# A change to a kernel

A Trainium2 kernel in raw Bass. Each change is traced through the code before it is run; then its result is given, and at the end why.

## The inputs

From the reference program:

~~~python
kernel_name = 'mk_adaln_ffn_d1_seqx_r8_f84b39'
~~~

The reference program's inputs, by name, type and shape:

~~~text
x: float32 [16, 128, 256]
cond_1024: float32 [16, 128]
L0_cond_W3: float32 [128, 256]
L0_cond_b3: float32 [256]
L0_cond_W2: float32 [256, 256]
L0_cond_b2: float32 [256]
L0_ffn_w1: float32 [1024, 256]
L0_ffn_w2: float32 [256, 1024]
~~~

## The kernel

This version passes the check below.

~~~python
import concourse.bass as bass
from concourse import mybir
from contextlib import ExitStack
def adaln_bit_ffn_kernel(
    nc: bass.Bass,
    x: bass.AP,
    cond: bass.AP,
    cond_w3: bass.AP,
    cond_b3: bass.AP,
    cond_w2: bass.AP,
    cond_b2: bass.AP,
    ffn_w1: bass.AP,
    ffn_w2: bass.AP,
    out: bass.AP,
):
    fp32 = mybir.dt.float32
    bf16 = mybir.dt.bfloat16
    fp16 = mybir.dt.float16
    ALU = mybir.AluOpType
    ACT = mybir.ActivationFunctionType
    AX = mybir.AxisListType
    B, N, D = x.shape
    Q = cond.shape[1]
    H = ffn_w1.shape[0]
    P = 128
    C = D // P
    K = H // P
    KH = K // 2
    HH = H // 2
    W = H * D
    EPS = 1e-5
    QMAX = 127.0
    Y_BASE = 128.0
    G_BASE = 1536.0
    W_BASE = 1.5 * 2.0 ** 23
    H_BANK = 512
    U = 2
    PAIRS = B // U
    Y_LAG, YT_LAG = 2, 4
    XT_SLOTS = 3
    G_LAG, O_LAG = 3, 4
    G_SLOTS, O_SLOTS = 4, 2
    B_PEEL = 4
    LAST = (B - 1) % G_SLOTS
    W_TOTAL_AT = [4, 6]
    WARM_UP = 8
    X_LOADS = [(0, 2), (2, 4), (4, 6), (6, 8), (8, 12), (12, B)]
    ctx = ExitStack()
    with ctx:
        def sb(name, shape, dt):
            return ctx.enter_context(nc.sbuf_tensor(name, shape, dt))
        def sem(name):
            return ctx.enter_context(nc.semaphore(name))
        x_sb = sb("x_sb", [P, B, D], fp32)
        cond_sb = sb("cond_sb", [B + C, Q], fp32)
        condT = sb("condT", [Q, B + C], fp32)
        cw3 = sb("cw3", [Q, D], fp32)
        cw2 = sb("cw2", [P, C, D], fp32)
        cb2 = sb("cb2", [P, D], fp32)
        w1_f = sb("w1_f", [P, K * D], fp32)
        w2_f = sb("w2_f", [P, C * H], fp32)
        w1_q = sb("w1_q", [P, K, D], bf16)
        w2_q = sb("w2_q", [P, C, H], bf16)
        w1T = sb("w1T", [P, C, H], bf16)
        w2T = sb("w2T", [P, K, D], bf16)
        abs_scratch = sb("abs_scratch", [P, 2, K * D], fp32)
        ident = sb("ident", [P, P], fp32)
        ident_bf = sb("ident_bf", [P, P], bf16)
        ident_h = sb("ident_h", [P, P], fp16)
        ones = sb("ones", [P, P], fp32)
        minus_base = sb("minus_base", [P, 1], fp32)
        q = sb("q", [P, B, C], fp32)
        n_q = sb("n_q", [P, B, C], fp32)
        x_sum = sb("x_sum", [P, 2, U, C], fp32)
        x_sum_q = sb("x_sum_q", [P, 2, U, C], fp32)
        w_rows = sb("w_rows", [P, 2], fp32)
        w_mean = sb("w_mean", [P, 2], fp32)
        w_neg = sb("w_neg", [P, 2], fp32)
        w_inv = sb("w_inv", [P, 2], fp32)
        xxT = sb("xxT", [P, XT_SLOTS, U, C, N], fp32)
        y = sb("y", [P, 2, U, D], fp32)
        y_max = sb("y_max", [P, 2, U], fp32)
        y_step = sb("y_step", [P, B], fp32)
        y_inv = sb("y_inv", [P, 2, U], fp32)
        yq = sb("yq", [P, 2, U, D], bf16)
        yqT = sb("yqT", [P, C, B * N], bf16)
        h_scale = sb("h_scale", [P, B], fp32)
        g = sb("g", [P, G_SLOTS, H], fp32)
        g_max = sb("g_max", [P, G_SLOTS], fp32)
        g_step = sb("g_step", [P, G_SLOTS], fp32)
        g_inv = sb("g_inv", [P, G_SLOTS], fp32)
        o_scale = sb("o_scale", [P, B], fp32)
        gq = sb("gq", [P, G_SLOTS, H], fp16)
        half_max = sb("half_max", [P, 2], fp32)
        gqT = sb("gqT", [P, G_SLOTS, K, N], bf16)
        banks = ctx.enter_context(nc.psum_tensor("banks", [P, 8, H_BANK], fp32))
        xT_ps = [banks[:, s, :].rearrange("p (u c n) -> p u c n", u=U, c=C) for s in (0, 1)]
        y_ps = [banks[:, s, :].rearrange("p (u d) -> p u d", u=U) for s in (2, 3)]
        yqT_ps = [banks[:, s, 0:U * D // 2].bitcast(bf16) for s in (4, 5)]
        w1T_ps = [banks[:, s, :].bitcast(bf16) for s in (6, 7)]
        w2T_ps = [banks[:, s, :].bitcast(bf16) for s in (2, 3)]
        small_ps = banks[:, 7, :]
        h_ps = [banks[:, 6:8, :], banks[:, 0:2, :]]
        gT_ps = [banks[:, s, :].bitcast(fp16) for s in (4, 5)]
        o_ps = [banks[:, s, 0:D] for s in (2, 3)]
        x_in = [sem(f"x_in{n}") for n in range(len(X_LOADS))]
        cond_in, cw3_in, cw2_in, cb2_in = (sem(n) for n in ("cond_in", "cw3_in", "cw2_in", "cb2_in"))
        w1_in, w2_in, stored = sem("w1_in"), sem("w2_in"), sem("stored")
        zeroed, ident_ok, ident16_ok, ones_ok = (sem(n) for n in ("zeroed", "ident_ok", "ident16_ok", "ones_ok"))
        condT_ps_ok, condT_ok, q_ps_ok, q_ok, n_q_ok = (
            sem(n) for n in ("condT_ps_ok", "condT_ok", "q_ps_ok", "q_ok", "n_q_ok"))
        w_rows_ok = [sem("w1_rows_ok"), sem("w2_rows_ok")]
        w_total_ok, w_mean_ok, w_inv_ok, w_clip_ok, w_based_ok = (
            sem(n) for n in ("w_total_ok", "w_mean_ok", "w_inv_ok", "w_clip_ok", "w_based_ok"))
        w_q_ok, wT_ps_ok, wT_act, wT_dve = (sem(n) for n in ("w_q_ok", "wT_ps_ok", "wT_act", "wT_dve"))
        xT_ps_ok, x_sum_ok, x_sum_q_ok, xxT_ok = (sem(n) for n in ("xT_ps_ok", "x_sum_ok", "x_sum_q_ok", "xxT_ok"))
        y_ps_ok, y_ok = sem("y_ps_ok"), sem("y_ok")
        y_step_ok, y_inv_ok, yq_ok, yqT_ps_ok, yqT_ok, h_scale_ok = (
            sem(n) for n in ("y_step_ok", "y_inv_ok", "yq_ok", "yqT_ps_ok", "yqT_ok", "h_scale_ok"))
        h_ok, g_ok, g_max_ok, g_step_ok, g_inv_ok, gq_ok = (
            sem(n) for n in ("h_ok", "g_ok", "g_max_ok", "g_step_ok", "g_inv_ok", "gq_ok"))
        gT_ps_ok, gqT_ok = sem("gT_ps_ok"), sem("gqT_ok")
        h_half_ok, g_half_ok, half_max_ok, gq_half_ok, gT_half_ok, gqT_half_ok = (
            sem(n) for n in ("h_half_ok", "g_half_ok", "half_max_ok", "gq_half_ok", "gT_half_ok", "gqT_half_ok"))
        o_scale_ok, o_ps_ok, o_ok = sem("o_scale_ok"), sem("o_ps_ok"), sem("o_ok")
        waited = sem("waited")
        block = ctx.enter_context(nc.Block())
        def wait_apart(eng, s, value):
            eng.wait_ge(s, value)
            eng.sem_inc(waited, 1)
        def store_one(eng, t):
            eng.wait_ge(o_ok, O_SLOTS + t + 1)
            eng.dma_start(out[t:t + 1].rearrange("b n d -> n b d"), x_sb[:, t:t + 1, :]).then_inc(stored, 16)
        def early(t, n):
            return isinstance(t, int) and t < n
        @block.sync
        def _(sp):
            def load_x(n):
                a, b = X_LOADS[n]
                sp.dma_start(x_sb[:, a:b, :], x[a:b].rearrange("b n d -> n b d")).then_inc(x_in[n], 16)
            load_x(0)
            sp.dma_start(cw3[:, :], cond_w3).then_inc(cw3_in, 16)
            load_x(1)
            load_x(2)
            load_x(3)
            sp.dma_start(w1_f[:, :].rearrange("p (k d) -> p k d", k=K),
                         ffn_w1.rearrange("(k p) d -> p k d", p=P)).then_inc(w1_in, 16)
            load_x(4)
            sp.dma_start(w2_f[:, :].rearrange("p (c h) -> p c h", c=C),
                         ffn_w2.rearrange("(c p) h -> p c h", p=P)).then_inc(w2_in, 16)
            load_x(5)
            with sp.Fori(0, B - B_PEEL - (U - 1), U) as t:
                sp.wait_ge(o_ok, O_SLOTS + t + U)
                sp.dma_start(out[bass.ds(t, U)].rearrange("b n d -> n b d"),
                             x_sb[:, bass.ds(t, U), :]).then_inc(stored, 16)
            for t in range(B - B_PEEL, B, 2):
                store_one(sp, t)
            sp.wait_ge(stored, 16 * ((B - B_PEEL) // U + B_PEEL))
        @block.gpsimd
        def _(pool):
            nc.gpsimd.memset(ident[:, :], 0.0).then_inc(zeroed, 1)
            pool.wait_ge(zeroed, 1)
            nc.gpsimd.affine_select(out=ident[:, :], in_=ident[:, :], compare_op=ALU.not_equal, fill=1.0,
                                    base=0, pattern=[[-1, P]], channel_multiplier=1).then_inc(ident_ok, 1)
            def y_integers(p):
                pool.wait_ge(y_inv_ok, p + 1)
                if p >= 2:
                    pool.wait_ge(yqT_ps_ok, p - 1)
                for u in range(U):
                    last = nc.gpsimd.tensor_scalar(yq[:, p % 2, u, :], y[:, p % 2, u, :], y_inv[:, p % 2, u:u + 1],
                                                   Y_BASE, ALU.mult, ALU.add)
                last.then_inc(yq_ok, 1)
            def w_based(n, w_f):
                pool.wait_ge(w_clip_ok, n + 1)
                nc.gpsimd.tensor_scalar(w_f[:, :], w_f[:, :], w_inv[:, n:n + 1], W_BASE,
                                        ALU.mult, ALU.add).then_inc(w_based_ok, 1)
            def w_integers(n, w_f, w_q):
                pool.wait_ge(w_based_ok, n + 1)
                nc.gpsimd.tensor_scalar(w_q, w_f[:, :], -W_BASE, 1.0, ALU.add, ALU.mult).then_inc(w_q_ok, 1)
            def g_integers(t, s):
                pool.wait_ge(g_inv_ok, t + 1)
                if not early(t, G_SLOTS):
                    wait_apart(pool, gT_ps_ok, t + 1 - G_SLOTS)
                nc.gpsimd.tensor_scalar(gq[:, s, :], g[:, s, :], g_inv[:, s:s + 1], G_BASE,
                                        ALU.mult, ALU.add).then_inc(gq_ok, 1)
            y_integers(0)
            y_integers(1)
            w_based(0, w1_f)
            y_integers(2)
            w_integers(0, w1_f, w1_q[:, :, :].rearrange("p k d -> p (k d)"))
            y_integers(3)
            w_based(1, w2_f)
            y_integers(4)
            w_integers(1, w2_f, w2_q[:, :, :].rearrange("p c h -> p (c h)"))
            y_integers(5)
            y_integers(6)
            g_integers(0, 0)
            y_integers(7)
            for t in range(1, B_PEEL):
                g_integers(t, t)
            with pool.Fori(B_PEEL, B - B_PEEL - 3, G_SLOTS) as i:
                for u in range(G_SLOTS):
                    g_integers(i + u, u)
            for t in range(B - B_PEEL, B - 1):
                g_integers(t, t % G_SLOTS)
            pool.wait_ge(g_inv_ok, B)
            pool.wait_ge(gT_ps_ok, B - G_SLOTS)
            nc.gpsimd.tensor_scalar(gq[:, LAST, HH:H], g[:, LAST, HH:H], g_inv[:, LAST:LAST + 1], G_BASE,
                                    ALU.mult, ALU.add).then_inc(gq_ok, 1)
        @block.scalar
        def _(act):
            act.dma_start(cond_sb[0:B, :], cond).then_inc(cond_in, 16)
            act.dma_start(cond_sb[B:B + C, :], cond_b3.rearrange("(c d) -> c d", c=C)).then_inc(cond_in, 16)
            act.dma_start(cw2[:, :, :], cond_w2.rearrange("(c p) e -> p c e", p=P)).then_inc(cw2_in, 16)
            act.dma_start(cb2[:, :], cond_b2.rearrange("(o e) -> o e", o=1).broadcast_to([P, D])).then_inc(cb2_in, 16)
            nc.scalar.preload_act_table(ACT.Gelu_apprx_tanh)
            def scaled_x(p):
                act.wait_ge(x_sum_q_ok, p + 1)
                if p == 0:
                    act.wait_ge(n_q_ok, 1)
                if p >= XT_SLOTS:
                    act.wait_ge(y_ps_ok, p + 1 - XT_SLOTS)
                for u in range(U):
                    for c in range(C):
                        last = nc.scalar.activation(xxT[:, p % XT_SLOTS, u, c, :], xT_ps[p % 2][:, u, c, :], ACT.Identity,
                                                    scale=n_q[:, U * p + u, c:c + 1], bias=x_sum_q[:, p % 2, u, c:c + 1])
                    last.then_inc(xxT_ok, 1)
            def turned_y(p):
                act.wait_ge(yqT_ps_ok, p + 1)
                nc.scalar.activation(
                    yqT[:, :, U * p * N:U * (p + 1) * N].rearrange("p c (u n) -> p u c n", u=U),
                    yqT_ps[p % 2].rearrange("p (u c n) -> p u c n", u=U, c=C),
                    ACT.Relu, bias=minus_base[:, :]).then_inc(yqT_ok, 1)
            def w_abs(n, w_f, w_in):
                act.wait_ge(w_in, 16)
                nc.scalar.activation(abs_scratch[:, n, :], w_f[:, :], ACT.Abs,
                                     accum_out=w_rows[:, n:n + 1]).then_inc(w_rows_ok[n], 1)
            def w_turned(n, wT_part, wT_ps):
                act.wait_ge(wT_ps_ok, n + 1)
                nc.scalar.copy(wT_part, wT_ps[0]).then_inc(wT_act, 1)
            for j in range(PAIRS):
                if j == 3:
                    w_abs(0, w1_f, w1_in)
                if j == PAIRS - 1:
                    w_turned(0, w1T[:, 0, :], w1T_ps)
                scaled_x(j)
                if j == 4:
                    w_abs(1, w2_f, w2_in)
                if j >= YT_LAG:
                    turned_y(j - YT_LAG)
            def gelu(t, s):
                act.wait_ge(h_ok, t + 1)
                if not early(t, G_SLOTS):
                    act.wait_ge(gq_ok, t + 1 - G_SLOTS)
                nc.scalar.activation(g[:, s, :], h_ps[s % 2].rearrange("p b n -> p (b n)"), ACT.Gelu_apprx_tanh,
                                     scale=h_scale[:, bass.ds(t, 1)]).then_inc(g_ok, 1)
            def turned_g(t, s):
                act.wait_ge(gT_ps_ok, t + 1)
                nc.scalar.activation(gqT[:, s, :, :].rearrange("p k n -> p (k n)"), gT_ps[s % 2], ACT.Copy,
                                     bias=-G_BASE).then_inc(gqT_ok, 1)
            act.wait_ge(h_scale_ok, 1)
            gelu(0, 0)
            turned_y(PAIRS - 4)
            gelu(1, 1)
            turned_y(PAIRS - 3)
            turned_y(PAIRS - 2)
            gelu(2, 2)
            w_turned(1, w2T[:, 0:KH, :].rearrange("p k d -> p (k d)"), w2T_ps)
            turned_y(PAIRS - 1)
            turned_g(0, 0)
            gelu(3, 3)
            act.wait_ge(h_scale_ok, 2)
            with act.Fori(B_PEEL, B - B_PEEL - 3, G_SLOTS) as i:
                for u in range(G_SLOTS):
                    turned_g(i + u - G_LAG, (u - G_LAG) % G_SLOTS)
                    gelu(i + u, u)
            for i in range(B - B_PEEL, B - 1):
                turned_g(i - G_LAG, (i - G_LAG) % G_SLOTS)
                gelu(i, i % G_SLOTS)
            turned_g(B - 1 - G_LAG, (B - 1 - G_LAG) % G_SLOTS)
            act.wait_ge(h_half_ok, 1)
            act.wait_ge(gq_ok, B - G_SLOTS)
            nc.scalar.activation(g[:, LAST, 0:HH], h_ps[LAST % 2][:, 0, :], ACT.Gelu_apprx_tanh,
                                 scale=h_scale[:, B - 1:B]).then_inc(g_half_ok, 1)
            act.wait_ge(h_ok, B)
            nc.scalar.activation(g[:, LAST, HH:H], h_ps[LAST % 2][:, 1, :], ACT.Gelu_apprx_tanh,
                                 scale=h_scale[:, B - 1:B]).then_inc(g_ok, 1)
            for t in range(B - G_LAG, B - 1):
                turned_g(t, t % G_SLOTS)
            act.wait_ge(gT_half_ok, 1)
            nc.scalar.activation(gqT[:, LAST, 0:KH, :].rearrange("p k n -> p (k n)"), gT_ps[1][:, 0:HH], ACT.Copy,
                                 bias=-G_BASE).then_inc(gqT_half_ok, 1)
            for t in range(B - B_PEEL + 1, B, 2):
                store_one(act, t)
        @block.vector
        def _(dve):
            nc.vector.memset(ones[:, :], 1.0).then_inc(ones_ok, 1)
            nc.vector.memset(minus_base[:, :], -Y_BASE)
            dve.wait_ge(ident_ok, 1)
            nc.vector.tensor_copy(ident_bf[:, :], ident[:, :]).then_inc(ident16_ok, 1)
            nc.vector.tensor_copy(ident_h[:, :], ident[:, :]).then_inc(ident16_ok, 1)
            def sums_of_x(p):
                dve.wait_ge(xT_ps_ok, p + 1)
                if p >= 2:
                    dve.wait_ge(x_sum_q_ok, p - 1)
                nc.vector.tensor_reduce(x_sum[:, p % 2], xT_ps[p % 2], AX.X, ALU.add).then_inc(x_sum_ok, 1)
            def sums_times_q(p):
                dve.wait_ge(x_sum_ok, p + 1)
                if p >= 2:
                    dve.wait_ge(xxT_ok, U * (p - 1))
                nc.vector.tensor_tensor(out=x_sum_q[:, p % 2], in0=x_sum[:, p % 2], in1=q[:, U * p:U * (p + 1), :],
                                        op=ALU.mult).then_inc(x_sum_q_ok, 1)
            dve.wait_ge(condT_ps_ok, 1)
            nc.vector.tensor_copy(condT[:, :], small_ps[:, 0:B + C]).then_inc(condT_ok, 1)
            sums_of_x(0)
            dve.wait_ge(condT_ok, 1)
            dve.wait_ge(q_ps_ok, 1)
            for c in range(C):
                nc.vector.tensor_scalar(q[:, :, c], small_ps[:, (c + 2) * B:(c + 3) * B], condT[:, B + c:B + c + 1], 0.0,
                                        ALU.add, ALU.max).then_inc(q_ok, 1)
            dve.wait_ge(q_ok, C)
            nc.vector.tensor_scalar(n_q[:, :, :], q[:, :, :], float(N), None, ALU.mult).then_inc(n_q_ok, 1)
            sums_times_q(0)
            def y_and_scale(p):
                s = p % 2
                dve.wait_ge(y_ps_ok, p + 1)
                if p >= 2:
                    dve.wait_ge(yq_ok, p - 1)
                for u in range(U):
                    nc.vector.tensor_tensor_reduce(out=y[:, s, u, :], in0=y_ps[s][:, u, :], in1=cb2[:, :], scale=1.0,
                                                   scalar=EPS, op0=ALU.add, op1=ALU.max,
                                                   accum_out=y_max[:, s, u:u + 1]).then_inc(y_ok, 1)
                dve.wait_ge(y_ok, U * (p + 1))
                nc.vector.tensor_scalar(y_step[:, U * p:U * (p + 1)], y_max[:, s, :], 1.0 / QMAX, None,
                                        ALU.mult).then_inc(y_step_ok, 1)
                dve.wait_ge(y_step_ok, p + 1)
                nc.vector.reciprocal(y_inv[:, s, :], y_step[:, U * p:U * (p + 1)]).then_inc(y_inv_ok, 1)
            def w_scale_and_clip(n, w_f):
                dve.wait_ge(w_total_ok, n + 1)
                nc.vector.tensor_scalar(w_mean[:, n:n + 1], small_ps[:, 4 * B + n:4 * B + n + 1], 1.0 / W, EPS,
                                        ALU.mult, ALU.max).then_inc(w_mean_ok, 1)
                dve.wait_ge(w_mean_ok, n + 1)
                nc.vector.tensor_scalar(w_neg[:, n:n + 1], w_mean[:, n:n + 1], -1.0, None, ALU.mult)
                nc.vector.reciprocal(w_inv[:, n:n + 1], w_mean[:, n:n + 1]).then_inc(w_inv_ok, 1)
                dve.wait_ge(w_inv_ok, n + 1)
                nc.vector.tensor_scalar(w_f[:, :], w_f[:, :], w_mean[:, n:n + 1], w_neg[:, n:n + 1],
                                        ALU.min, ALU.max).then_inc(w_clip_ok, 1)
            def w_turned(n, wT_part, wT_ps):
                dve.wait_ge(wT_ps_ok, n + 1)
                nc.vector.tensor_copy(wT_part, wT_ps[1]).then_inc(wT_dve, 1)
            def scale_of_h(a, b):
                dve.wait_ge(y_step_ok, b)
                nc.vector.tensor_scalar(h_scale[:, U * a:U * b], y_step[:, U * a:U * b], w_mean[:, 0:1], None,
                                        ALU.mult).then_inc(h_scale_ok, 1)
            dve.sem_inc(o_ok, O_SLOTS)
            for j in range(1, PAIRS):
                if j == PAIRS - 1:
                    w_turned(0, w1T[:, 1, :], w1T_ps)
                sums_of_x(j)
                sums_times_q(j)
                if j in W_TOTAL_AT:
                    w_scale_and_clip(W_TOTAL_AT.index(j), [w1_f, w2_f][W_TOTAL_AT.index(j)])
                if j == PAIRS - 1:
                    scale_of_h(0, PAIRS - 3)
                if j == Y_LAG:
                    dve.wait_ge(cb2_in, 16)
                if j >= Y_LAG:
                    y_and_scale(j - Y_LAG)
            def g_largest(t, s):
                dve.wait_ge(g_ok, t + 1)
                nc.vector.tensor_reduce(g_max[:, s:s + 1], g[:, s, :], AX.X, ALU.max,
                                        apply_absolute_value=True).then_inc(g_max_ok, 1)
            def g_scale(t, s):
                dve.wait_ge(g_max_ok, t + 1)
                nc.vector.tensor_scalar(g_step[:, s:s + 1], g_max[:, s:s + 1], EPS, 1.0 / QMAX,
                                        ALU.max, ALU.mult).then_inc(g_step_ok, 1)
                dve.wait_ge(g_step_ok, t + 1)
                nc.vector.reciprocal(g_inv[:, s:s + 1], g_step[:, s:s + 1]).then_inc(g_inv_ok, 1)
                nc.vector.tensor_scalar(o_scale[:, bass.ds(t, 1)], g_step[:, s:s + 1], w_mean[:, 1:2], None,
                                        ALU.mult).then_inc(o_scale_ok, 1)
            def output(t, s):
                dve.wait_ge(o_ps_ok, t + 1)
                dve.wait_ge(o_scale_ok, t + 1)
                x_t = x_sb[:, bass.ds(t, 1), :].rearrange("p b d -> p (b d)")
                nc.vector.scalar_tensor_tensor(out=x_t, in0=o_ps[s % O_SLOTS], scalar=o_scale[:, bass.ds(t, 1)],
                                               in1=x_t, op0=ALU.mult, op1=ALU.add).then_inc(o_ok, 1)
            y_and_scale(PAIRS - 2)
            for i in range(B_PEEL):
                g_largest(i, i)
                g_scale(i, i)
                if i == 0:
                    y_and_scale(PAIRS - 1)
                    scale_of_h(PAIRS - 3, PAIRS)
                if i == 1:
                    w_turned(1, w2T[:, KH:K, :].rearrange("p k d -> p (k d)"), w2T_ps)
            with dve.Fori(B_PEEL, B - B_PEEL - 3, G_SLOTS) as i:
                for u in range(G_SLOTS):
                    g_largest(i + u, u)
                    output(i + u - O_LAG, u)
                    g_scale(i + u, u)
            for i in range(B - B_PEEL, B - 1):
                g_largest(i, i % G_SLOTS)
                output(i - O_LAG, i % G_SLOTS)
                g_scale(i, i % G_SLOTS)
            dve.wait_ge(g_half_ok, 1)
            nc.vector.tensor_reduce(half_max[:, 0:1], g[:, LAST, 0:HH], AX.X, ALU.max,
                                    apply_absolute_value=True).then_inc(half_max_ok, 1)
            dve.wait_ge(g_ok, B)
            nc.vector.tensor_reduce(half_max[:, 1:2], g[:, LAST, HH:H], AX.X, ALU.max,
                                    apply_absolute_value=True).then_inc(half_max_ok, 1)
            output(B - 1 - O_LAG, LAST)
            dve.wait_ge(half_max_ok, 2)
            nc.vector.tensor_tensor(out=g_max[:, LAST:LAST + 1], in0=half_max[:, 0:1], in1=half_max[:, 1:2],
                                    op=ALU.max).then_inc(g_max_ok, 1)
            g_scale(B - 1, LAST)
            dve.wait_ge(g_inv_ok, B)
            dve.wait_ge(gT_ps_ok, B - G_SLOTS)
            nc.vector.tensor_scalar(gq[:, LAST, 0:HH], g[:, LAST, 0:HH], g_inv[:, LAST:LAST + 1], G_BASE,
                                    ALU.mult, ALU.add).then_inc(gq_half_ok, 1)
            for t in range(B - O_LAG, B - 2):
                output(t, t % G_SLOTS)
            dve.wait_ge(gT_ps_ok, B)
            nc.vector.tensor_scalar(gqT[:, LAST, KH:K, :].rearrange("p k n -> p (k n)"), gT_ps[0][:, 0:HH], -G_BASE,
                                    None, ALU.add).then_inc(gqT_ok, 1)
            for t in range(B - 2, B):
                output(t, t % G_SLOTS)
        @block.tensor
        def _(pe):
            def turn_x(p):
                for n, (a, b) in enumerate(X_LOADS):
                    if a == U * p:
                        pe.wait_ge(x_in[n], 16)
                if p >= 2:
                    pe.wait_ge(xxT_ok, U * (p - 1))
                for u in range(U):
                    for c in range(C):
                        last = nc.tensor.transpose(xT_ps[p % 2][:, u, c, :], x_sb[:, U * p + u, c * P:(c + 1) * P],
                                                   ident[:, :])
                last.then_inc(xT_ps_ok, 1)
            def y_product(p, tiles=range(U)):
                if p >= 2:
                    pe.wait_ge(y_ok, U * (p - 1))
                for u in tiles:
                    pe.wait_ge(xxT_ok, U * p + u + 1)
                    for c in range(C):
                        last = nc.tensor.matmul(y_ps[p % 2][:, u, :], xxT[:, p % XT_SLOTS, u, c, :], cw2[:, c, :],
                                                start=c == 0, stop=c == C - 1)
                if U - 1 in tiles:
                    last.then_inc(y_ps_ok, 1)
            def turn_y(p):
                pe.wait_ge(yq_ok, p + 1)
                if p >= 2:
                    pe.wait_ge(yqT_ok, p - 1)
                for u in range(U):
                    for c in range(C):
                        at = (u * C + c) * N
                        last = nc.tensor.transpose(yqT_ps[p % 2][:, at:at + N], yq[:, p % 2, u, c * P:(c + 1) * P],
                                                   ident_bf[:, :])
                last.then_inc(yqT_ps_ok, 1)
            def w_total(n):
                pe.wait_ge(w_rows_ok[n], 1)
                if n == 0:
                    pe.wait_ge(q_ok, C)
                if n == 1:
                    pe.wait_ge(w_mean_ok, 1)
                nc.tensor.matmul(small_ps[:, 4 * B + n:4 * B + n + 1], ones[:, :], w_rows[:, n:n + 1],
                                 start=True, stop=True).then_inc(w_total_ok, 1)
            def turn_w1():
                pe.wait_ge(w_q_ok, 1)
                pe.wait_ge(w_mean_ok, 2)
                for c in range(C):
                    for k in range(K):
                        last = nc.tensor.transpose(w1T_ps[c][:, k * P:(k + 1) * P], w1_q[:, k, c * P:(c + 1) * P],
                                                   ident_bf[:, :])
                last.then_inc(wT_ps_ok, 1)
            def turn_w2():
                pe.wait_ge(w_q_ok, 2)
                pe.wait_ge(y_ok, B)
                for k in range(K):
                    for c in range(C):
                        at = (k % KH) * D + c * P
                        last = nc.tensor.transpose(w2T_ps[k // KH][:, at:at + P], w2_q[:, c, k * P:(k + 1) * P],
                                                   ident_bf[:, :])
                last.then_inc(wT_ps_ok, 1)
            def turn_cond():
                pe.wait_ge(cond_in, 32)
                nc.tensor.transpose(small_ps[:, 0:B + C], cond_sb[:, :], ident[0:B + C, 0:B + C]).then_inc(condT_ps_ok, 1)
            def q_product():
                pe.wait_ge(condT_ok, 1)
                pe.wait_ge(cw3_in, 16)
                for c in range(C):
                    at = (c + 2) * B
                    last = nc.tensor.matmul(small_ps[:, at:at + B], cw3[:, c * P:(c + 1) * P], condT[:, 0:B],
                                            start=True, stop=True)
                last.then_inc(q_ps_ok, 1)
            pe.wait_ge(ones_ok, 1)
            for _ in range(WARM_UP):
                nc.tensor.matmul(banks[:, 6, 0:P], ones[:, :], ones[:, :], start=True, stop=True)
            pe.wait_ge(ident_ok, 1)
            turn_cond()
            turn_x(0)
            q_product()
            turn_x(1)
            pe.wait_ge(ident16_ok, 2)
            pe.wait_ge(cw2_in, 16)
            y_product(0, [0])
            for j in range(2, PAIRS):
                turn_x(j)
                if j == PAIRS - 1:
                    turn_w1()
                if j in W_TOTAL_AT:
                    y_product(j - Y_LAG, [0])
                    w_total(W_TOTAL_AT.index(j))
                y_product(j - Y_LAG, [1] if j == Y_LAG or j in W_TOTAL_AT else range(U))
                if j >= YT_LAG:
                    turn_y(j - YT_LAG)
            def h_product(t, s):
                if not early(t, 2):
                    pe.wait_ge(g_ok, t - 1)
                for c in range(C):
                    for n in range(H // H_BANK):
                        last = nc.tensor.matmul(h_ps[s % 2][:, n, :], yqT[:, c, bass.ds(t * N, N)],
                                                w1T[:, c, n * H_BANK:(n + 1) * H_BANK], start=c == 0, stop=c == C - 1)
                last.then_inc(h_ok, 1)
            def turn_g(t, s):
                pe.wait_ge(gq_ok, t + 1)
                for k in range(K):
                    last = nc.tensor.transpose(gT_ps[s % 2][:, k * N:(k + 1) * N], gq[:, s, k * P:(k + 1) * P],
                                               ident_h[:, :])
                last.then_inc(gT_ps_ok, 1)
            def o_product(t, s):
                pe.wait_ge(gqT_ok, t + 1)
                pe.wait_ge(o_ok, t + 1)
                for k in range(K):
                    last = nc.tensor.matmul(o_ps[s % O_SLOTS], gqT[:, s, k, :], w2T[:, k, :],
                                            start=k == 0, stop=k == K - 1)
                last.then_inc(o_ps_ok, 1)
            pe.wait_ge(wT_act, 1)
            pe.wait_ge(wT_dve, 1)
            h_product(0, 0)
            y_product(PAIRS - 2)
            turn_y(PAIRS - 4)
            pe.wait_ge(xxT_ok, B)
            h_product(1, 1)
            y_product(PAIRS - 1)
            turn_y(PAIRS - 3)
            turn_y(PAIRS - 2)
            h_product(2, 2)
            turn_w2()
            turn_y(PAIRS - 1)
            pe.wait_ge(yqT_ok, PAIRS - 1)
            turn_g(0, 0)
            h_product(3, 3)
            pe.wait_ge(yqT_ok, PAIRS)
            pe.wait_ge(wT_act, 2)
            pe.wait_ge(wT_dve, 2)
            with pe.Fori(B_PEEL, B - B_PEEL - 3, G_SLOTS) as i:
                for u in range(G_SLOTS):
                    turn_g(i + u - G_LAG, (u - G_LAG) % G_SLOTS)
                    h_product(i + u, u)
                    o_product(i + u - O_LAG, (u - O_LAG) % G_SLOTS)
            for i in range(B - B_PEEL, B - 1):
                turn_g(i - G_LAG, (i - G_LAG) % G_SLOTS)
                h_product(i, i % G_SLOTS)
                o_product(i - O_LAG, (i - O_LAG) % G_SLOTS)
            turn_g(B - 1 - G_LAG, (B - 1 - G_LAG) % G_SLOTS)
            pe.wait_ge(g_ok, B - 2)
            for n, done in enumerate([h_half_ok, h_ok]):
                for c in range(C):
                    last = nc.tensor.matmul(h_ps[LAST % 2][:, n, :], yqT[:, c, (B - 1) * N:B * N],
                                            w1T[:, c, n * H_BANK:(n + 1) * H_BANK], start=c == 0, stop=c == C - 1)
                last.then_inc(done, 1)
            for t in range(B - 1 - O_LAG, B - 2):
                o_product(t, t % G_SLOTS)
                if t + 2 <= B - 2:
                    turn_g(t + 2, (t + 2) % G_SLOTS)
            pe.wait_ge(gq_half_ok, 1)
            for k in range(KH):
                last = nc.tensor.transpose(gT_ps[1][:, k * N:(k + 1) * N], gq[:, LAST, k * P:(k + 1) * P], ident_h[:, :])
            last.then_inc(gT_half_ok, 1)
            pe.wait_ge(gq_ok, B)
            pe.wait_ge(gqT_ok, B - 1)
            for k in range(KH):
                last = nc.tensor.transpose(gT_ps[0][:, k * N:(k + 1) * N], gq[:, LAST, (KH + k) * P:(KH + k + 1) * P],
                                           ident_h[:, :])
            last.then_inc(gT_ps_ok, 1)
            o_product(B - 2, (B - 2) % G_SLOTS)
            pe.wait_ge(o_ok, B)
            for half, done in enumerate([gqT_half_ok, gqT_ok]):
                pe.wait_ge(done, B if half else 1)
                for k in range(half * KH, (half + 1) * KH):
                    last = nc.tensor.matmul(o_ps[LAST % O_SLOTS], gqT[:, LAST, k, :], w2T[:, k, :],
                                            start=k == 0, stop=k == K - 1)
            last.then_inc(o_ps_ok, 1)
_INS = ['x', 'cond_1024', 'L0_cond_W3', 'L0_cond_b3', 'L0_cond_W2', 'L0_cond_b2', 'L0_ffn_w1', 'L0_ffn_w2']
_OUT = ((16, 128, 256), 'float32')
def kernel(**inputs):
    import numpy as _np
    import concourse.bacc as _bacc
    from concourse import mybir as _mybir
    from concourse.bass_utils import run_bass_kernel_spmd as _run
    nc = _bacc.Bacc("TRN2", target_bir_lowering=False, num_devices=1)
    arrays, args = {}, []
    for name in _INS:
        a = _np.ascontiguousarray(inputs[name])
        arrays[f"in_{name}_dram"] = a
        args.append(nc.dram_tensor(f"in_{name}_dram", a.shape, _mybir.dt.from_np(a.dtype), kind="ExternalInput").ap())
    shape, dtype = _OUT
    args.append(nc.dram_tensor("out_dram", shape, _mybir.dt.from_np(_np.dtype(dtype)), kind="ExternalOutput").ap())
    adaln_bit_ffn_kernel(nc, *args)
    r = _run(nc, [arrays], core_ids=[0])
    return r.results[0]["out_dram"]
~~~

## The check

Each version is built for the chip and then run in the instruction-level simulator with its race detector on. The run must end, and the outputs must be finite and agree with the reference within bounds. A version can fail by a data race, a semaphore race, a deadlock, NaN or inf, wrong values, a read of memory that it has not written, or a refusal by the build. The simulator fills memory that was never written with NaN and refuses most reads of bytes that still belong to an earlier tile.

## Change 1, to the kernel above

~~~diff
--- before.py
+++ after.py
@@ -61,8 +61,8 @@
         w2_f = sb("w2_f", [P, C * H], fp32)
         w1_q = sb("w1_q", [P, K, D], bf16)
         w2_q = sb("w2_q", [P, C, H], bf16)
-        w1T = sb("w1T", [P, C, H], bf16)
-        w2T = sb("w2T", [P, K, D], bf16)
+        w1T = sb("w1T", [P, K, C, P], bf16)
+        w2T = sb("w2T", [P, C, K, P], bf16)
         abs_scratch = sb("abs_scratch", [P, 2, K * D], fp32)
         ident = sb("ident", [P, P], fp32)
         ident_bf = sb("ident_bf", [P, P], bf16)
@@ -110,6 +110,7 @@
         condT_ps_ok, condT_ok, q_ps_ok, q_ok, n_q_ok = (
             sem(n) for n in ("condT_ps_ok", "condT_ok", "q_ps_ok", "q_ok", "n_q_ok"))
         w_rows_ok = [sem("w1_rows_ok"), sem("w2_rows_ok")]
+        wT_in = sem("wT_in")
         w_total_ok, w_mean_ok, w_inv_ok, w_clip_ok, w_based_ok = (
             sem(n) for n in ("w_total_ok", "w_mean_ok", "w_inv_ok", "w_clip_ok", "w_based_ok"))
         w_q_ok, wT_ps_ok, wT_act, wT_dve = (sem(n) for n in ("w_q_ok", "wT_ps_ok", "wT_act", "wT_dve"))
@@ -149,6 +150,10 @@
             sp.dma_start(w2_f[:, :].rearrange("p (c h) -> p c h", c=C),
                          ffn_w2.rearrange("(c p) h -> p c h", p=P)).then_inc(w2_in, 16)
             load_x(5)
+            sp.wait_ge(w_q_ok, 1)
+            sp.dma_start_transpose(w1T[:, :, :, :].rearrange("p k c d -> p (k c) d"), w1_q[:, :, :].rearrange("p k d -> p (k d)")).then_inc(wT_in, 16)
+            sp.wait_ge(w_q_ok, 2)
+            sp.dma_start_transpose(w2T[:, :, :, :].rearrange("p c k d -> p (c k) d"), w2_q[:, :, :].rearrange("p c h -> p (c h)")).then_inc(wT_in, 16)
             with sp.Fori(0, B - B_PEEL - (U - 1), U) as t:
                 sp.wait_ge(o_ok, O_SLOTS + t + U)
                 sp.dma_start(out[bass.ds(t, U)].rearrange("b n d -> n b d"),
@@ -241,8 +246,6 @@
             for j in range(PAIRS):
                 if j == 3:
                     w_abs(0, w1_f, w1_in)
-                if j == PAIRS - 1:
-                    w_turned(0, w1T[:, 0, :], w1T_ps)
                 scaled_x(j)
                 if j == 4:
                     w_abs(1, w2_f, w2_in)
@@ -265,7 +268,6 @@
             turned_y(PAIRS - 3)
             turned_y(PAIRS - 2)
             gelu(2, 2)
-            w_turned(1, w2T[:, 0:KH, :].rearrange("p k d -> p (k d)"), w2T_ps)
             turned_y(PAIRS - 1)
             turned_g(0, 0)
             gelu(3, 3)
@@ -354,8 +356,6 @@
                                         ALU.mult).then_inc(h_scale_ok, 1)
             dve.sem_inc(o_ok, O_SLOTS)
             for j in range(1, PAIRS):
-                if j == PAIRS - 1:
-                    w_turned(0, w1T[:, 1, :], w1T_ps)
                 sums_of_x(j)
                 sums_times_q(j)
                 if j in W_TOTAL_AT:
@@ -391,8 +391,6 @@
                 if i == 0:
                     y_and_scale(PAIRS - 1)
                     scale_of_h(PAIRS - 3, PAIRS)
-                if i == 1:
-                    w_turned(1, w2T[:, KH:K, :].rearrange("p k d -> p (k d)"), w2T_ps)
             with dve.Fori(B_PEEL, B - B_PEEL - 3, G_SLOTS) as i:
                 for u in range(G_SLOTS):
                     g_largest(i + u, u)
@@ -506,8 +504,6 @@
             y_product(0, [0])
             for j in range(2, PAIRS):
                 turn_x(j)
-                if j == PAIRS - 1:
-                    turn_w1()
                 if j in W_TOTAL_AT:
                     y_product(j - Y_LAG, [0])
                     w_total(W_TOTAL_AT.index(j))
@@ -520,7 +516,7 @@
                 for c in range(C):
                     for n in range(H // H_BANK):
                         last = nc.tensor.matmul(h_ps[s % 2][:, n, :], yqT[:, c, bass.ds(t * N, N)],
-                                                w1T[:, c, n * H_BANK:(n + 1) * H_BANK], start=c == 0, stop=c == C - 1)
+                                                w1T[:, n * KH:(n + 1) * KH, c, :], start=c == 0, stop=c == C - 1)
                 last.then_inc(h_ok, 1)
             def turn_g(t, s):
                 pe.wait_ge(gq_ok, t + 1)
@@ -532,11 +528,10 @@
                 pe.wait_ge(gqT_ok, t + 1)
                 pe.wait_ge(o_ok, t + 1)
                 for k in range(K):
-                    last = nc.tensor.matmul(o_ps[s % O_SLOTS], gqT[:, s, k, :], w2T[:, k, :],
+                    last = nc.tensor.matmul(o_ps[s % O_SLOTS], gqT[:, s, k, :], w2T[:, :, k, :],
                                             start=k == 0, stop=k == K - 1)
                 last.then_inc(o_ps_ok, 1)
-            pe.wait_ge(wT_act, 1)
-            pe.wait_ge(wT_dve, 1)
+            pe.wait_ge(wT_in, 16)
             h_product(0, 0)
             y_product(PAIRS - 2)
             turn_y(PAIRS - 4)
@@ -546,14 +541,12 @@
             turn_y(PAIRS - 3)
             turn_y(PAIRS - 2)
             h_product(2, 2)
-            turn_w2()
             turn_y(PAIRS - 1)
             pe.wait_ge(yqT_ok, PAIRS - 1)
             turn_g(0, 0)
             h_product(3, 3)
             pe.wait_ge(yqT_ok, PAIRS)
-            pe.wait_ge(wT_act, 2)
-            pe.wait_ge(wT_dve, 2)
+            pe.wait_ge(wT_in, 32)
             with pe.Fori(B_PEEL, B - B_PEEL - 3, G_SLOTS) as i:
                 for u in range(G_SLOTS):
                     turn_g(i + u - G_LAG, (u - G_LAG) % G_SLOTS)
@@ -568,7 +561,7 @@
             for n, done in enumerate([h_half_ok, h_ok]):
                 for c in range(C):
                     last = nc.tensor.matmul(h_ps[LAST % 2][:, n, :], yqT[:, c, (B - 1) * N:B * N],
-                                            w1T[:, c, n * H_BANK:(n + 1) * H_BANK], start=c == 0, stop=c == C - 1)
+                                            w1T[:, n * KH:(n + 1) * KH, c, :], start=c == 0, stop=c == C - 1)
                 last.then_inc(done, 1)
             for t in range(B - 1 - O_LAG, B - 2):
                 o_product(t, t % G_SLOTS)
@@ -589,7 +582,7 @@
             for half, done in enumerate([gqT_half_ok, gqT_ok]):
                 pe.wait_ge(done, B if half else 1)
                 for k in range(half * KH, (half + 1) * KH):
-                    last = nc.tensor.matmul(o_ps[LAST % O_SLOTS], gqT[:, LAST, k, :], w2T[:, k, :],
+                    last = nc.tensor.matmul(o_ps[LAST % O_SLOTS], gqT[:, LAST, k, :], w2T[:, :, k, :],
                                             start=k == 0, stop=k == K - 1)
             last.then_inc(o_ps_ok, 1)
 _INS = ['x', 'cond_1024', 'L0_cond_W3', 'L0_cond_b3', 'L0_cond_W2', 'L0_cond_b2', 'L0_ffn_w1', 'L0_ffn_w2']
~~~

### Trace

**Step 1: the hunks.** Sizes are B=16, N=128, D=256, C=2, H=1024, K=8, KH=4, PAIRS=8.
- Buffers: `w1T` becomes [P,K,C,P] and `w2T` becomes [P,C,K,P], with the byte counts unchanged.
- `wT_in`: one new semaphore.
- SP: two `dma_start_transpose` calls, gated on `w_q_ok` 1 and 2, each adding 16 to `wT_in`.
- ACT: both `w_turned` calls go, and with them the waits on `wT_ps_ok`.
- DVE: both `w_turned` calls go, likewise.
- PE: `turn_w1()` goes, with its waits `w_q_ok` 1 and `w_mean_ok` 2. It wrote banks 6 and 7.
- PE: `turn_w2()` goes, with its waits `w_q_ok` 2 and `y_ok` 16. It wrote banks 2 and 3.
- PE: the `wT_act`/`wT_dve` waits become `wT_in` 16 and `wT_in` 32.
- Matmuls: new slices `w1T[:, n*KH:(n+1)*KH, c, :]` and `w2T[:, :, k, :]`, in the loops and in the tail.

**Step 2: do the new layouts hold the right numbers?** `w1_q[p,k,d]` is row k·128+p of W1. Seen as [128, 2048], block j=k·2+c holds columns c·128.. of row group k. Transposed by blocks, this gives `w1T[a,k,c,b] = w1_q[b,k,c·128+a]`.
- For n=0, c=1 the operand is k=0..3, 4×128=512 hidden units in order. For n=1 it is k=4..7. That matches `h_ps[:, n, :]`.
- For W2, block j=c·8+k gives `w2T[a,c,k,b] = w2_q[b,c,k·128+a]`. The slice at k has 2×128=256 columns in order of D, matching `o_ps`.

The index arithmetic agrees, assuming the blockwise meaning of the transpose. The builder's own shape handling is not printed.

**Step 3: is the transfer legal?** The Trainium skill's DMA page asks for HWDGE, an SBUF destination, a 2-byte dtype and a partition count divisible by 16. SP, SBUF, bf16 and 128 satisfy these. Two transposing streams would corrupt each other, but both transposes are issued from SP, which that page counts as one stream. The ACT loads are plain DMAs.

**Step 4: are the sources written before they are read?** `w_integers` puts `.then_inc(w_q_ok, 1)` on the Pool instruction that writes the whole of `w1_q`, then of `w2_q`. SP waits for 1 and then 2, and nothing rewrites them. Could SP's new waits form a cycle? `w_q_ok` 2 needs `w_clip_ok` 2 from DVE at j=6, which needs `w_total(1)`, `w2_in` and earlier pairs. `load_x(5)` is already issued before either wait. No path returns to an SP store, so there is no cycle here.

**Step 5: `wT_in`.** Two DMAs add to one counter. SP issues the second after `sp.wait_ge(w_q_ok, 2)`, with no wait for the first to complete. PE waits for 16 in between. The DMA page says increments arrive in pieces as the engines finish, and that with two DMAs in flight on one semaphore a wait for the first's count can be filled by the second's. Does anything keep the second from starting until PE has passed 16? Its gate is `w_q_ok` 2, reached through Pool's `w_integers(1)` after `y_integers(4)`. That needs `y_inv_ok` 5 and `yqT_ps_ok` 3, meaning PE's `turn_y(2)` at j=6, which comes before the 16 wait. So the gate does not depend on PE passing that wait. The wait for 16 can be met by mixed increments, a semaphore race by the text of the rules. On a likely schedule the second transpose starts some microseconds after the first.

**Step 6: which orders went with `turn_w1`?** The removed line was `pe.wait_ge(w_mean_ok, 2)`. `small_ps = banks[:, 7, :]`, and `w_total(1)` writes column 4·16+1=65. DVE reads it with `small_ps[:, 4 * B + n:4 * B + n + 1]` at n=1, in iteration j=6, and then increments `w_mean_ok` to 2. `h_ps[0]` is `banks[:, 6:8, :]`, so `h_product(0,0)` with n=1 writes bank 7, columns 0..511, column 65 included.

Does another wait put that read before that write? PE after `w_total(1)`:
- `y_product(4,[1])`: `y_ok` ≥ 6 and `xxT_ok` ≥ 10.
- `turn_y(2)`: `yq_ok` ≥ 3, `yqT_ok` ≥ 1.
- j=7, `turn_x(7)`: `xxT_ok` ≥ 12, meaning `scaled_x(5)`, meaning `x_sum_q_ok` 6, from DVE iteration j=5.
- `y_product(5)`: `y_ok` ≥ 8, which is `y_and_scale(3)`, DVE iteration j=5; `xxT_ok` ≥ 12.
- `turn_y(3)`: `yq_ok` ≥ 4, Pool's `y_integers(3)`, needing `y_inv_ok` 4, again DVE j=5; `yqT_ok` ≥ 2.
- `pe.wait_ge(wT_in, 16)`: the first transpose, needing `w_q_ok` 1, so only `w_clip_ok` 1 from DVE j=4.
- `h_product(0,0)`: `early(0, 2)` is true, so it has no wait.

Every chain ends in DVE iteration j=5 or earlier. The read of column 65 is in j=6, after `sums_of_x(6)` and `sums_times_q(6)`. Even mixed `wT_in` increments are no guaranteed edge from the second transpose. Nothing orders the read before the overwrite. The PSUM page adds that a TensorE write and a VectorE read of one bank × quadrant at once is a collision.

**Step 7: does `turn_w2` take an order away as well?** `y_ok` 16 kept banks 2 and 3 from being overwritten while DVE read `y_ps`. The next writer is `o_product(0)`, after `pe.wait_ge(yqT_ok, PAIRS)`. `yqT_ok` 8 comes from `turned_y(7)`, after `turn_y(7)`, `yq_ok` 8 and `y_inv_ok` 8, all after DVE's `y_ok` 16. That closes banks 2 and 3. `h_product(1,1)` on banks 0 and 1 keeps `xxT_ok` 16, and the `gT_ps` banks keep the `yqT_ok` waits.

**Step 8: the other earlier readers of bank 7.** The `condT` copy is closed by `condT_ok` in `q_product`. The `q` reads are closed by `q_ok` in `w_total(0)`, and column 64 by `w_mean_ok` 1 in `w_total(1)`. Only column 65 lost its wait.

**Step 9: weighing.** Two faults stand. The bank 7 pair has no happens-before edge on any schedule, and it is met at `h_product(0,0)`. The mixed `wT_in` count guards that same point, but the second transpose's increments probably come later, after Pool's two long passes over W2. The forecast is that the detector reports first the unordered DVE read and PE write in bank 7, with a semaphore race as the main alternative.

Verdict before the run: it fails with a data race (chance of passing: 4 in 100).

### Result

The version failed with a data race.

~~~text
PsumBankConflict: PSUM bank conflict (core 0): PE WRITE(banks) and the earlier DVE READ(banks) both use PSUM bank 7, partitions 0-31, and nothing orders them: the earlier instruction is DVE instruction #51 and engine PE is only synchronized with DVE instructions through #48.
Prior Instruction I-463 : DVE TensorScalarPtr wait:S[w_total_ok]>=2 out=[dt.float32@w_mean_set+1:[[2, 128], [1, 1]]] in=[dt.float32@banks_set+3649:[[4096, 128], [1, 1]], 0.000003814697265625, 0.00001] op0=AluOpType.mult reverse0=False op1=AluOpType.max reverse1=False apply_transpose=False is_tensor_scalar_addr=False is_scalar_tensor_tensor=False is_tensor_tensor_scan=False negate_second_output=False  update:S[w_mean_ok]++1
Current Instruction I-855 :  PE Matmult out=[dt.float32@banks_set+3584:[[4096, 128], [1, 512]]] in=[dt.bfloat16@w1T_set+1024:[[2048, 128], [256, 4], [1, 128]], dt.bfloat16@yqT_set:[[4096, 128], [1, 128]]] start_tensor_calc=True stop_tensor_calc=False tile_size=(128, 128) tile_position=(0, 0) 
  F
~~~

## Trying a fix

Step 6 found this: `banks_set+3649` is column 65 of bank 7, read by DVE #51; PE, synchronized through #48, overwrites it at 3584 in `h_product(0, 0)`. Restore `w_mean_ok` 2. Step 5's mixed `wT_in` count needs ordering too. The message is cut after `F`.

~~~diff
--- before.py
+++ after.py
@@ -153,4 +153,5 @@
             sp.wait_ge(w_q_ok, 1)
             sp.dma_start_transpose(w1T[:, :, :, :].rearrange("p k c d -> p (k c) d"), w1_q[:, :, :].rearrange("p k d -> p (k d)")).then_inc(wT_in, 16)
+            sp.wait_ge(wT_in, 16)
             sp.wait_ge(w_q_ok, 2)
             sp.dma_start_transpose(w2T[:, :, :, :].rearrange("p c k d -> p (c k) d"), w2_q[:, :, :].rearrange("p c h -> p (c h)")).then_inc(wT_in, 16)
@@ -532,4 +533,5 @@
                                             start=k == 0, stop=k == K - 1)
                 last.then_inc(o_ps_ok, 1)
+            pe.wait_ge(w_mean_ok, 2)
             pe.wait_ge(wT_in, 16)
             h_product(0, 0)
~~~

The increment to `w_mean_ok` 2 rides on the column 65 read itself, so PE now writes bank 7 after it. DVE reaches it after `w_total(1)`, already issued, so no cycle arises. SP starts the second transpose only after the first has counted 16, so PE's wait for 16 cannot be filled by mixed increments. What remains open is the blockwise result of `dma_start_transpose`, whose values the failed run never compared. Chance of passing: 83 in 100.

The patched version passed the check.

The pass confirms that the two waits together close the fault without a cycle, and that the kernel's outputs, which depend on both transposes, meet the bounds; the patched version was not run on a chip. The `w_mean_ok` wait cures the reported pair. The SP wait, not tested alone, gives up any overlap of the two transposes; a semaphore for each would keep the counts apart without that. The rest of the change is kept.

## Why change 1 failed

Two engines' accesses to one quadrant of one PSUM bank need an order even when the data belong to different tenants. The passing kernel ordered the read of column 65 before `h_product(0, 0)` twice: by `pe.wait_ge(w_mean_ok, 2)` inside `turn_w1`, and by `pe.wait_ge(wT_dve, 1)`, because DVE ran `w_turned(0)` in iteration j=7, after the read.

A chip could be harmed (not run). The Trainium skill's PSUM page says a TensorE write and a VectorE read overlapping in one bank × quadrant raise `PSUM_COLLISION`, with mostly wrong data read. A matmul landing first would replace the total of W2.

The trace in hindsight. The verdict was right. Step 6 decided it: it followed the lost `w_mean_ok` wait to column 65 and found every remaining PE wait ending in DVE iteration j=5 or earlier, which the message supports.

One slip, also in step 6: "so only `w_clip_ok` 1 from DVE j=4". Pool runs `y_integers(2)` before `w_integers(0)`, so `w_q_ok` 1 also needs `y_inv_ok` 3. That too comes from j=4, so the conclusion stands. Step 6 also named only `pe.wait_ge(w_mean_ok, 2)` as the removed line; the loss of `pe.wait_ge(wT_dve, 1)` is part of why no order is left.

The shared `wT_in` count in step 5 does not appear in the printed part of the message. An increment that a wait did not count is safe when it is ordered after the wait or after the increments that the wait counted; the failing version had neither order. The patched version has the second: SP issues the second transpose after the first's full count. Step 2 left the builder's handling of the transpose shape unseen; the patched version keeps those calls and layouts and meets the bounds.

To carry over. When a change moves work off an engine and deletes a helper, list the waits inside that helper and the waits on its results. For each, check whether it also ordered another access, such as one by a different tenant of the same PSUM bank and quadrant, and either find a remaining wait that covers that access or put one back.
